# Ordering of the TensorE score and weight matmuls against the VectorE masking passes in a pipelined attention and FFN kernel written in raw Bass

A Trainium2 kernel in raw Bass, reviewed for correctness before it was run.

## The reference

~~~python
import numpy as np
import jax
import jax.numpy as jnp
def _softmax(x, axis=-1):
    return jax.nn.softmax(x, axis=axis)
def _gelu(x):
    return jax.nn.gelu(x, approximate=True)
def _silu(x):
    return jax.nn.silu(x)
def _sigmoid(x):
    return jax.nn.sigmoid(x)
def _layernorm(x, axis=-1, eps=1e-05):
    m = jnp.mean(x, axis=axis, keepdims=True)
    v = jnp.var(x, axis=axis, keepdims=True)
    return (x - m) / jnp.sqrt(v + eps)
def _scatter_add(tgt, idx, src, axis=0):
    return tgt.at[idx].add(src)
def _segment_sum(src, seg, n):
    return jax.ops.segment_sum(src, seg, n)
kernel_name = 'mk_sandwich_d1_jaxref_r8_ac9704'
def setup_inputs(seed: int=0):
    np.random.seed(seed)
    _w = jnp.asarray
    def _L0_attn_setup():
        import jax, jax.numpy as jnp
        import numpy as np
        B, T, D = (4, 128, 128)
        H, DK, DV = (16, 32, 32)
        GAMMA = 0.99
        def _xavier(key, shape, gain=0.1):
            fan_in, fan_out = shape
            lim = gain * jnp.sqrt(6.0 / (fan_in + fan_out))
            return jax.random.uniform(key, shape, jnp.float32, -lim, lim)
        def _hla_forward(x, Wq, Wk, Wv, Wo):
            Bs, Ts, _ = x.shape
            q = (x @ Wq).reshape(Bs, Ts, H, DK).transpose(1, 0, 2, 3)
            k = (x @ Wk).reshape(Bs, Ts, H, DK).transpose(1, 0, 2, 3)
            v = (x @ Wv).reshape(Bs, Ts, H, DV).transpose(1, 0, 2, 3)
            S_K0 = jnp.zeros((Bs, H, DK, DK), x.dtype)
            C_QV0 = jnp.zeros((Bs, H, DK, DV), x.dtype)
            G0 = jnp.zeros((Bs, H, DK, DV), x.dtype)
            def step(carry, qkv):
                S_K, C_QV, G = carry
                q_t, k_t, v_t = qkv
                C_prev = GAMMA * C_QV
                k_C = jnp.einsum('bhk,bhkv->bhv', k_t, C_prev)
                G = GAMMA * G + k_t[..., :, None] * k_C[..., None, :]
                S_K = GAMMA * S_K + k_t[..., :, None] * k_t[..., None, :]
                C_QV = C_prev + q_t[..., :, None] * v_t[..., None, :]
                S_C = jnp.einsum('bhij,bhjv->bhiv', S_K, C_QV)
                o_t = jnp.einsum('bhk,bhkv->bhv', q_t, S_C - G)
                return ((S_K, C_QV, G), o_t)
            _, outs = jax.lax.scan(step, (S_K0, C_QV0, G0), (q, k, v))
            out = outs.transpose(1, 0, 2, 3).reshape(Bs, Ts, H * DV)
            return out @ Wo
        key = jax.random.key(seed)
        kx, kq, kk, kv, ko = jax.random.split(key, 5)
        return {'x': jax.random.normal(kx, (B, T, D), jnp.float32), 'Wq': _xavier(kq, (D, H * DK)), 'Wk': _xavier(kk, (D, H * DK)), 'Wv': _xavier(kv, (D, H * DV)), 'Wo': _xavier(ko, (H * DV, D))}
    _L0_attn_in = _L0_attn_setup()
    def _L0_ffn_setup():
        import jax, jax.numpy as jnp
        import numpy as np
        D_IN, D_HID = (128, 512)
        def _ternary(key, shape):
            return jax.random.randint(key, shape, -1, 2).astype(jnp.float32)
        def _tlin(x, w, s):
            return jnp.einsum('bsi,oi->bso', x, w) * s
        key = jax.random.key(seed)
        ks = jax.random.split(key, 12)
        inv = lambda fan: 1.0 / np.sqrt(fan).astype(np.float32)
        return {'x': jax.random.normal(ks[0], (4, 256, D_IN), dtype=jnp.float32), 'w1_w': _ternary(ks[1], (D_HID, D_IN)), 'w1_s': jax.random.uniform(ks[2], (D_HID,), dtype=jnp.float32) * inv(D_IN), 'w2_w': _ternary(ks[3], (D_HID, D_IN)), 'w2_s': jax.random.uniform(ks[4], (D_HID,), dtype=jnp.float32) * inv(D_IN), 'h1_w': _ternary(ks[5], (D_HID, D_HID)), 'h1_s': jax.random.uniform(ks[6], (D_HID,), dtype=jnp.float32) * inv(D_HID), 'h2_w': _ternary(ks[7], (D_HID, D_HID)), 'h2_s': jax.random.uniform(ks[8], (D_HID,), dtype=jnp.float32) * inv(D_HID), 'w3_w': _ternary(ks[9], (D_IN, D_HID)), 'w3_s': jax.random.uniform(ks[10], (D_IN,), dtype=jnp.float32) * inv(D_HID)}
    _L0_ffn_in = _L0_ffn_setup()
    _d = {'L0_attn_x': _L0_attn_in['x'], 'L0_attn_Wq': _L0_attn_in['Wq'], 'L0_attn_Wk': _L0_attn_in['Wk'], 'L0_attn_Wv': _L0_attn_in['Wv'], 'L0_attn_Wo': _L0_attn_in['Wo'], 'L0_ffn_w1_w': _L0_ffn_in['w1_w'], 'L0_ffn_w1_s': _L0_ffn_in['w1_s'], 'L0_ffn_w2_w': _L0_ffn_in['w2_w'], 'L0_ffn_w2_s': _L0_ffn_in['w2_s'], 'L0_ffn_h1_w': _L0_ffn_in['h1_w'], 'L0_ffn_h1_s': _L0_ffn_in['h1_s'], 'L0_ffn_h2_w': _L0_ffn_in['h2_w'], 'L0_ffn_h2_s': _L0_ffn_in['h2_s'], 'L0_ffn_w3_w': _L0_ffn_in['w3_w'], 'L0_ffn_w3_s': _L0_ffn_in['w3_s']}
    _x0 = _d['L0_attn_x']
    _d['L0_attn_x'] = jax.random.normal(jax.random.fold_in(jax.random.key(seed), 1), (16, 512, 128), dtype=_x0.dtype)
    del _x0
    return _d
def reference(L0_attn_x, L0_attn_Wq, L0_attn_Wk, L0_attn_Wv, L0_attn_Wo, L0_ffn_w1_w, L0_ffn_w1_s, L0_ffn_w2_w, L0_ffn_w2_s, L0_ffn_h1_w, L0_ffn_h1_s, L0_ffn_h2_w, L0_ffn_h2_s, L0_ffn_w3_w, L0_ffn_w3_s):
    def _L0_attn_ref(x, Wq, Wk, Wv, Wo):
        import jax, jax.numpy as jnp
        import numpy as np
        B, T, D = (4, 128, 128)
        H, DK, DV = (16, 32, 32)
        GAMMA = 0.99
        def _xavier(key, shape, gain=0.1):
            fan_in, fan_out = shape
            lim = gain * jnp.sqrt(6.0 / (fan_in + fan_out))
            return jax.random.uniform(key, shape, jnp.float32, -lim, lim)
        def _hla_forward(x, Wq, Wk, Wv, Wo):
            Bs, Ts, _ = x.shape
            q = (x @ Wq).reshape(Bs, Ts, H, DK).transpose(1, 0, 2, 3)
            k = (x @ Wk).reshape(Bs, Ts, H, DK).transpose(1, 0, 2, 3)
            v = (x @ Wv).reshape(Bs, Ts, H, DV).transpose(1, 0, 2, 3)
            S_K0 = jnp.zeros((Bs, H, DK, DK), x.dtype)
            C_QV0 = jnp.zeros((Bs, H, DK, DV), x.dtype)
            G0 = jnp.zeros((Bs, H, DK, DV), x.dtype)
            def step(carry, qkv):
                S_K, C_QV, G = carry
                q_t, k_t, v_t = qkv
                C_prev = GAMMA * C_QV
                k_C = jnp.einsum('bhk,bhkv->bhv', k_t, C_prev)
                G = GAMMA * G + k_t[..., :, None] * k_C[..., None, :]
                S_K = GAMMA * S_K + k_t[..., :, None] * k_t[..., None, :]
                C_QV = C_prev + q_t[..., :, None] * v_t[..., None, :]
                S_C = jnp.einsum('bhij,bhjv->bhiv', S_K, C_QV)
                o_t = jnp.einsum('bhk,bhkv->bhv', q_t, S_C - G)
                return ((S_K, C_QV, G), o_t)
            _, outs = jax.lax.scan(step, (S_K0, C_QV0, G0), (q, k, v))
            out = outs.transpose(1, 0, 2, 3).reshape(Bs, Ts, H * DV)
            return out @ Wo
        return _hla_forward(x, Wq, Wk, Wv, Wo)
    def _L0_ffn_ref(x, w1_w, w1_s, w2_w, w2_s, h1_w, h1_s, h2_w, h2_s, w3_w, w3_s):
        import jax, jax.numpy as jnp
        import numpy as np
        D_IN, D_HID = (128, 512)
        def _ternary(key, shape):
            return jax.random.randint(key, shape, -1, 2).astype(jnp.float32)
        def _tlin(x, w, s):
            return jnp.einsum('bsi,oi->bso', x, w) * s
        h = jax.nn.silu(_tlin(x, w1_w, w1_s)) * _tlin(x, w2_w, w2_s)
        h = jax.nn.gelu(_tlin(h, h1_w, h1_s), approximate=False)
        h = jax.nn.gelu(_tlin(h, h2_w, h2_s), approximate=False)
        return _tlin(h, w3_w, w3_s)
    x = L0_attn_x
    x = x + _layernorm(_L0_attn_ref(_layernorm(x, axis=-1), L0_attn_Wq, L0_attn_Wk, L0_attn_Wv, L0_attn_Wo), axis=-1)
    x = x + _layernorm(_L0_ffn_ref(_layernorm(x, axis=-1), L0_ffn_w1_w, L0_ffn_w1_s, L0_ffn_w2_w, L0_ffn_w2_s, L0_ffn_h1_w, L0_ffn_h1_s, L0_ffn_h2_w, L0_ffn_h2_s, L0_ffn_w3_w, L0_ffn_w3_s), axis=-1)
    return x
_drawn_inputs = setup_inputs
def setup_inputs(seed=0):
    import zlib
    import numpy as np
    out = dict(_drawn_inputs(seed))
    spreads = {}
    factors = {}
    for name, (base, spread) in spreads.items():
        noise = np.random.default_rng([zlib.crc32(name.encode()), seed]).standard_normal(out[name].shape)
        drawn = base * np.exp(spread * noise) if base else spread * noise
        out[name] = jnp.asarray(drawn.astype(out[name].dtype))
    for name, factor in factors.items():
        out[name] = (out[name] * factor).astype(out[name].dtype)
    return out
~~~

## The kernel before

This version failed with a data race:

~~~text
PsumBankConflict: PSUM bank conflict (core 0): PE WRITE(ps_aw) and the earlier DVE READ(ps_aw) both use PSUM bank 0, partitions 0-31, and nothing orders them: the earlier instruction is DVE instruction #37 and engine PE is only synchronized with DVE instructions through #35. Two engines may not access one 2048-byte PSUM bank within the same 32-partition quadrant at the same time, reads included and whether or not their bytes overlap (here partitions 0-127 on DVE and 0-127 on PE): the bank is one single-ported RAM per partition and the hardware does not arbitrate. On trn2 the NEFF runs to completion and NRT reports TRAINIUM_NC_ERROR_TYPE_PSUM_COLLISION (NRT_EXEC_COMPLETED_WITH_ERR, code 1004), a colliding read can return corrupted data and a colliding Activation or DVE write is mostly dropped; measured for every pairing of a PE write, an Activation read or write and a DVE read or write in one block, clean across quadrants and across banks. Order the two with a semaphore wait, or put them on different banks. (neuron-cc's scheduler fences such pairs, in a pass concourse does not run; Tile serializes the accesses to each PSUM bank.)
Prior Instruction I-7898 : DVE TensorTensor out=[dt.float32@dm_set:[[1024, 128], [1, 512]]] in=[dt.float32@ps_aw_set:[[1024, 128], [128, 2], [512, 2], [1, 128]], dt.float32@dmask_set:[[128, 128], [0, 2], [0, 2], [1, 128]]] op=AluOpType.mult  update:S[scores_masked]++1
[cut]
~~~

~~~python
from contextlib import ExitStack
import numpy as np
import concourse.bass as bass
from concourse import mybir
B, T, D = 16, 512, 128
H, DK = 16, 32
HID = 512
DECAY = 0.99
EPS = 1e-5
P = 128
NG = H // 4
NC = T // P
ITEMS = NG * NC
NU = NG * (NC - 1)
NM = HID // P
F32 = mybir.dt.float32
F32R = mybir.dt.float32r
ALU = mybir.AluOpType
ACT = mybir.ActivationFunctionType
NEWTON = 1
ROOT_STEPS = 2 + 5 * NEWTON
LOAD, LN1, XT, PROJ = -14, -12, -10, -8
LOAD_RES, WO, LN2A, LN2B, XT2, W12, H1, H2, W3, LN3 = 8, 19, 20, 21, 22, 23, 25, 29, 33, 34
FIRST_LOOPED, END_LOOPED = 3, B - 1
FIRST, END = -1, B + 2
def fills(slot):
    out = []
    for kind, off in (("w3", W3), ("wo", WO), ("xt2", XT2), ("xt", XT)):
        if off % ITEMS == slot:
            out.append((kind, 0, off))
    for kind, off in (("h1", H1), ("h2", H2)):
        for m in range(NM):
            if (off + m) % ITEMS == slot:
                out.append((kind, m, off + m))
    for m in range(NM):
        if (W12 + m // 2) % ITEMS == slot:
            out += [("gate", m, W12 + m // 2), ("up", m, W12 + m // 2)]
    for g in range(NG):
        off = PROJ + 4 * g
        for n, use in enumerate([("left", 2 * g), ("right", 2 * g), ("left", 2 * g + 1),
                                 ("right", 2 * g + 1), ("kv", 2 * g), ("kv", 2 * g + 1)]):
            if (off + n // 3) % ITEMS == slot:
                out.append((*use, off + n // 3))
    return out
RING = [(s, *use) for s in range(ITEMS) for use in fills(s)]
assert len(RING) % 2 == 0
def constants():
    k = DECAY ** -np.arange(T, dtype=np.float64)
    r, t = np.arange(P)[:, None], np.arange(P)[None, :]
    tri = (r <= t).astype(np.float64)
    p_mask = np.stack([tri / k[c * P:(c + 1) * P][None, :] for c in range(NC)], 1)
    d_mask = tri * (DECAY ** (t - r).astype(np.float64) - 1.0)
    quad = np.arange(P) // DK
    right_scale = np.where((quad % 2 == 1)[:, None], k[None, :], 1.0)
    tok_kappa = k.reshape(NC, P).T
    eps_t = EPS * k.reshape(NC, P).T ** 4
    sk = np.zeros((P, 2, 2, DK))
    e = np.zeros((P, 2, DK))
    for row in range(P):
        h, part = quad[row] // 2, quad[row] % 2
        sk[row, h] = 1.0 if part == 0 else 0.0
        if part:
            sk[row, h, 0] = -1.0
        e[row, h] = 1.0
    out = {"c_tri": tri, "c_pmask": p_mask.reshape(P, NC * P), "c_dmask": d_mask,
           "c_rscale": right_scale, "c_kappa": tok_kappa, "c_eps": eps_t,
           "c_small": np.tile(np.repeat([-0.5, 1.5, EPS, 1.0], NC), (P, 1)),
           "c_sk": sk.reshape(P, -1), "c_e": e.reshape(P, -1), "c_id": np.eye(P)}
    return {n: np.ascontiguousarray(a.astype(np.float32)) for n, a in out.items()}
def build(nc, x, w_left, w_kv, w_o, w_1, w_2, h_1, h_2, w_3, f_1, f_2, f_h1, f_h2, f_3, tables, out):
    with ExitStack() as ctx:
        def sb(name, shape, dt=F32):
            return ctx.enter_context(nc.sbuf_tensor(name, shape, dt))
        def bank(name):
            return ctx.enter_context(nc.psum_tensor(name, [P, 512], F32))
        def sem(name):
            return ctx.enter_context(nc.semaphore(name))
        def halves(name, n):
            return sb(name + "_hi", [P, n], F32R), sb(name + "_lo", [P, n], F32R)
        wl, wkv = halves("wl", 8 * P), halves("wkv", 2 * 512)
        wr = halves("wr", 8 * P)
        w1, w2 = halves("w1", HID), halves("w2", HID)
        wh1, wh2 = halves("wh1", NM * HID), halves("wh2", NM * HID)
        wo = sb("wo", [P, NG, D])
        w3 = sb("w3", [P, NM, D])
        sc1, sc2, sch1, sch2 = (sb(n, [P, NM]) for n in ("sc1", "sc2", "sch1", "sch2"))
        tri, dmask = sb("tri", [P, P]), sb("dmask", [P, P])
        pmask = sb("pmask", [P, NC, P])
        rscale = sb("rscale", [P, T])
        kappa, eps_t = sb("kappa", [P, NC]), sb("eps_t", [P, NC])
        skmask = sb("skmask", [P, 2, 2 * DK])
        emask = sb("emask", [P, 2, DK])
        ident = sb("ident", [P, P])
        small, held = sb("small", [P, 4, NC]), sb("held", [P, 1])
        xin, x2 = sb("xin", [P, NC, D]), sb("x2", [P, NC, D])
        xn2 = sb("xn2", [P, NC, D])
        stats, mv = sb("stats", [P, 4, NC, 6]), sb("mv", [P, 4, NC, 2])
        rstd, newton = sb("rstd", [P, 4, NC]), sb("newton", [P, 4, NC])
        xt, xt2 = halves("xt", T), halves("xt2", T)
        left, right = sb("left", [P, NG, 2, T]), sb("right", [P, NG, 2, T])
        kn, vn = sb("kn", [P, NG, NC, P]), sb("vn", [P, NG, NC, P])
        kk = sb("kk", [P, 2, P])
        pm, dm, wt = sb("pm", [P, 2, 4, P]), sb("dm", [P, 2, 4, P]), sb("wt", [P, 2, 4, P])
        skbd = sb("skbd", [P, 2, 2, 2 * DK])
        ebd = sb("ebd", [P, 2, 2, DK])
        qpn = sb("qpn", [P, 2, 2, P])
        ot = sb("ot", [P, NG, T])
        silu = sb("silu", [P, HID])
        pre = sb("pre", [P, 2, T])
        hid, gel = halves("hid", NM * T), halves("gel", NM * T)
        gel2 = sb("gel2", [P, NM, T])
        outt = gel2[:, 0, :].rearrange("p (c d) -> p c d", c=NC)
        ps_aw = ctx.enter_context(nc.psum_tensor("ps_aw", [P, 2, 512], F32))
        ps_x, ps_o = bank("ps_x"), bank("ps_o")
        ps_sk, ps_e = bank("ps_sk"), bank("ps_e")
        ps_f = [bank("ps_f0"), bank("ps_f1")]
        aw_v = ps_aw[:].rearrange("p k (w r t) -> p w r k t", w=2, r=2)
        a_v, w_v = aw_v[:, 0], aw_v[:, 1]
        x_v = ps_x[:, 0:2 * P].rearrange("p (r t) -> p r t", r=2)
        t_v = ps_o[:, P:3 * P].rearrange("p (r t) -> p r t", r=2)
        sk_v = ps_sk[:, 0:4 * DK].rearrange("p (r f) -> p r f", r=2)
        e_v = ps_e[:, 0:2 * DK].rearrange("p (r f) -> p r f", r=2)
        f_v = [b[:].rearrange("p (c d) -> p c d", c=4) for b in ps_f]
        s_raw, s_const, s_split, s_consts = sem("raw_loaded"), sem("const_loaded"), sem("weights_split"), sem("hi_written")
        s_x, s_xr, s_out = sem("x_loaded"), sem("xres_loaded"), sem("out_stored")
        s_ln = [sem(f"ln{i}_step") for i in range(4)]
        s_xt, s_xhi, s_xlo = sem("xt_ready"), sem("xt_hi"), sem("xt_lo")
        s_xt2, s_x2hi, s_x2lo = sem("xt2_ready"), sem("xt2_hi"), sem("xt2_lo")
        s_left, s_right, s_kv = sem("left_ready"), sem("right_ready"), sem("kv_ready")
        s_leftc, s_rightc, s_kn, s_vn = sem("left_copied"), sem("right_copied"), sem("k_copied"), sem("v_copied")
        s_kk = sem("kappa_k")
        s_a, s_m = sem("scores_ready"), sem("scores_masked")
        s_xr_, s_p, s_d = sem("pd_ready"), sem("p_copied"), sem("d_copied")
        s_sk, s_skbd = sem("sk_ready"), sem("sk_spread")
        s_t, s_qpn = sem("qp_turned"), sem("qp_copied")
        s_w, s_wt = sem("weights_ready"), sem("weights_masked")
        s_o, s_ot = sem("o_ready"), sem("o_copied")
        s_e, s_ebd = sem("e_ready"), sem("e_spread")
        s_y, s_x2 = sem("y_ready"), sem("x2_added")
        s_gate, s_up, s_silu, s_h = sem("gate_ready"), sem("up_ready"), sem("silu_done"), sem("h_done")
        s_hhi, s_hlo = sem("pre_hi"), sem("pre_lo")
        s_h1, s_g1, s_h2, s_g2 = sem("h1_ready"), sem("gelu1_done"), sem("h2_ready"), sem("gelu2_done")
        s_w3, s_fin = sem("w3_ready"), sem("out_added")
        s_wr = sem("right_weights_written")
        s_root = [sem(f"ln{i}_root_step") for i in range(4)]
        def count(bb, per, index):
            return bb * per + (index + 1)
        def wait(eng, s, n):
            if not isinstance(n, int) or n > 0:
                eng.wait_ge(s, n)
        def has(it, off):
            return not isinstance(it, int) or 0 <= it - off // ITEMS < B
        def batch(it, off):
            return it - off // ITEMS
        def items(it, slot, lag):
            j = slot - lag
            bb = it if j >= 0 else it - 1
            if isinstance(bb, int) and not 0 <= bb < B:
                return None
            j %= ITEMS
            return bb, j, j // NC, j % NC
        def runs(eng, body):
            for it in range(FIRST, FIRST_LOOPED):
                body(it)
            with eng.Fori(FIRST_LOOPED, END_LOOPED) as it:
                body(it)
            for it in range(END_LOOPED, END):
                body(it)
        def freed_by(kind, n):
            return {
                "xt": [(s_xhi, 1, 0), (s_xlo, 1, 0)],
                "xt2": [(s_x2hi, 1, 0), (s_x2lo, 1, 0)],
                "left": [(s_leftc, 8, n)], "right": [(s_rightc, 8, n)],
                "kv": [(s_kn, 8, n), (s_vn, 8, n)],
                "wo": [(s_ln[1], 3, 2)], "w3": [(s_ln[3], 3, 2)],
                "gate": [(s_silu, 4, n)], "up": [(s_h, 4, n)],
                "h1": [(s_g1, 4, n)], "h2": [(s_g2, 4, n)],
            }[kind]
        def ring_place(kind, n):
            return next(i for i, u in enumerate(RING) if u[1:3] == (kind, n))
        def fill_bank(kind, n):
            return ring_place(kind, n) % 2
        def wait_bank_free(pe, it, kind, n):
            i = ring_place(kind, n)
            for back in range(2, 3 * len(RING), 2):
                turn, at = divmod(i - back, len(RING))
                _, pkind, pn, poff = RING[at]
                pit = it + turn
                if isinstance(pit, int) and not 0 <= pit - poff // ITEMS < B:
                    if pit < FIRST:
                        return
                    continue
                for s, per, index in freed_by(pkind, pn):
                    wait(pe, s, count(batch(pit, poff), per, index))
                return
        NCONST = 10 + 4 + 3
        block = ctx.enter_context(nc.Block())
        raw_names = [("left", w_left, wl, 8 * P), ("kv", w_kv, wkv, 2 * 512), ("1", w_1, w1, HID), ("2", w_2, w2, HID)] + [
            (f"h1{k}", h_1[:, k * HID:(k + 1) * HID], (wh1[0][:, k * HID:(k + 1) * HID], wh1[1][:, k * HID:(k + 1) * HID]), HID) for k in range(NM)] + [
            (f"h2{k}", h_2[:, k * HID:(k + 1) * HID], (wh2[0][:, k * HID:(k + 1) * HID], wh2[1][:, k * HID:(k + 1) * HID]), HID) for k in range(NM)]
        stage = [left[:, 0].rearrange("p a b -> p (a b)"), left[:, 1].rearrange("p a b -> p (a b)"),
                 left[:, 2].rearrange("p a b -> p (a b)")[:, 0:512], left[:, 2].rearrange("p a b -> p (a b)")[:, 512:1024],
                 left[:, 3].rearrange("p a b -> p (a b)")[:, 0:512], left[:, 3].rearrange("p a b -> p (a b)")[:, 512:1024],
                 right[:, 0].rearrange("p a b -> p (a b)")[:, 0:512], right[:, 0].rearrange("p a b -> p (a b)")[:, 512:1024],
                 right[:, 1].rearrange("p a b -> p (a b)")[:, 0:512], right[:, 1].rearrange("p a b -> p (a b)")[:, 512:1024],
                 right[:, 2].rearrange("p a b -> p (a b)")[:, 0:512], right[:, 2].rearrange("p a b -> p (a b)")[:, 512:1024]]
        raw3 = right[:, 3, 0, :].rearrange("p (m d) -> p m d", m=NM)
        row3 = right[:, 3, 1, 0:D]
        NSTAGE = len(stage)
        @block.sync
        def _(sp):
            consts = [(tri[:], "c_tri"), (dmask[:], "c_dmask"), (pmask[:].rearrange("p c t -> p (c t)"), "c_pmask"),
                      (rscale[:], "c_rscale"), (kappa[:], "c_kappa"), (eps_t[:], "c_eps"),
                      (skmask[:].rearrange("p a b -> p (a b)"), "c_sk"), (emask[:].rearrange("p a b -> p (a b)"), "c_e"),
                      (ident[:], "c_id"), (small[:].rearrange("p a b -> p (a b)"), "c_small")]
            def load(it):
                if has(it, LOAD):
                    bb = batch(it, LOAD)
                    wait(sp, s_xt, count(bb, 1, -1))
                    sp.dma_start(xin[:], x[bb].rearrange("(c p) d -> p c d", p=P)).then_inc(s_x, 16)
            def body(it):
                for slot in range(ITEMS):
                    if slot == LOAD % ITEMS and it is not FIRST:
                        load(it)
                    if slot == LOAD_RES % ITEMS and has(it, LOAD_RES):
                        bb = batch(it, LOAD_RES)
                        wait(sp, s_xt2, count(bb, 1, -1))
                        sp.dma_start(xn2[:], x[bb].rearrange("(c p) d -> p c d", p=P)).then_inc(s_xr, 16)
                    if slot == LN3 % ITEMS and has(it, LN3):
                        bb = batch(it, LN3)
                        wait(sp, s_fin, count(bb, 1, 0))
                        sp.dma_start(out[bb].rearrange("(c p) d -> p c d", p=P), outt).then_inc(s_out, 16)
            load(FIRST)
            for n, (dst, name) in enumerate(consts):
                sp.dma_start(dst, tables[name]).then_inc(s_const, 16)
            for dst, src in ((sc1, f_1), (sc2, f_2), (sch1, f_h1), (sch2, f_h2)):
                sp.dma_start(dst[:], src).then_inc(s_const, 16)
            sp.dma_start(wo[:], w_o.rearrange("(g p) d -> p g d", p=P)).then_inc(s_const, 16)
            sp.dma_start(raw3, w_3.rearrange("(m p) d -> p m d", p=P)).then_inc(s_const, 16)
            sp.dma_start(row3, f_3).then_inc(s_const, 16)
            for n, (_, src, _, _) in enumerate(raw_names):
                sp.dma_start(stage[n], src).then_inc(s_raw, 16)
            runs(sp, body)
            sp.wait_ge(s_out, 16 * B)
        @block.tensor
        def _(pe):
            mm = nc.tensor.matmul
            def three(dst, lo_hi_l, lo_hi_r, start=True, stop=True):
                (lh, ll), (rh, rl) = lo_hi_l, lo_hi_r
                mm(dst, ll, rh, start=start, stop=False)
                mm(dst, lh, rl, start=False, stop=False)
                return mm(dst, lh, rh, start=False, stop=stop)
            def scores(bb, j, g, c):
                n = count(bb, ITEMS, j)
                if c == 0:
                    wait(pe, s_leftc, count(bb, 8, 2 * g + 1))
                    wait(pe, s_rightc, count(bb, 8, 2 * g + 1))
                wait(pe, s_wt, n - 2)
                for h in range(4):
                    r, q = h // 2, 64 * (h % 2) + DK
                    m = mm(a_v[:, r, h % 2, :], left[q:q + DK, g, r, c * P:(c + 1) * P],
                           right[q:q + DK, g, r, c * P:(c + 1) * P], start=True, stop=True)
                m.then_inc(s_a, 1)
            def pd(bb, j, g, c):
                n, b2 = count(bb, ITEMS, j), j % 2
                if c == 0:
                    wait(pe, s_kn, count(bb, 8, 2 * g + 1))
                else:
                    wait(pe, s_skbd, count(bb, NU, 3 * g + c - 1))
                wait(pe, s_m, n)
                wait(pe, s_p, n - 1)
                wait(pe, s_d, n - 1)
                for r in range(2):
                    if c:
                        mm(x_v[:, r, :], skbd[:, r].rearrange("p a b -> p (a b)"), right[:, g, r, c * P:(c + 1) * P],
                           start=True, stop=False, skip_group_check=True)
                    for part, src in ((0, dm), (1, pm)):
                        for hh in range(2):
                            q, h = 64 * hh + DK * part, 2 * r + hh
                            m = mm(x_v[q:q + DK, r, :], kn[:, g, c, h * DK:(h + 1) * DK], src[:, b2, h, :],
                                   start=(c == 0), stop=True, skip_group_check=True)
                m.then_inc(s_xr_, 1)
            def update_sk(bb, j, g, c):
                u = 3 * g + c
                wait(pe, s_kk, count(bb, NU, u))
                wait(pe, s_skbd, count(bb, NU, u - 1))
                for r in range(2):
                    for hh in range(2):
                        h, q = 2 * r + hh, 64 * hh
                        kh = kn[:, g, c, h * DK:(h + 1) * DK]
                        kkh = kk[:, u % 2, h * DK:(h + 1) * DK]
                        for row, col, src in ((q, 0, kkh), (q, DK, kh), (q + DK, 0, kh), (q + DK, DK, kh)):
                            m = mm(sk_v[row:row + DK, r, col:col + DK], kh, src, start=(c == 0 and r == 0 and col == 0),
                                   stop=True, skip_group_check=True)
                m.then_inc(s_sk, 1)
            def turn_qp(bb, j, g, c):
                u = 3 * g + c
                wait(pe, s_p, count(bb, ITEMS, j))
                wait(pe, s_qpn, count(bb, NU, u - 1))
                for r in range(2):
                    m = nc.tensor.transpose(t_v[:, r, :], left[:, g, r, c * P:(c + 1) * P], ident[:])
                m.then_inc(s_t, 1)
            def weights(bb, j, g, c, newest):
                n = count(bb, ITEMS, j)
                if newest:
                    wait(pe, s_m, count(newest[0], ITEMS, newest[1]))
                wait(pe, s_p, n)
                wait(pe, s_d, n)
                wait(pe, s_wt, n - 1)
                for h in range(4):
                    r, q = h // 2, 64 * (h % 2)
                    m = mm(w_v[:, r, h % 2, :], left[q:q + 64, g, r, c * P:(c + 1) * P],
                           right[q:q + 64, g, r, c * P:(c + 1) * P], start=True, stop=True)
                m.then_inc(s_w, 1)
            def outputs(bb, j, g, c):
                n, b2 = count(bb, ITEMS, j), j % 2
                if c == 0:
                    wait(pe, s_vn, count(bb, 8, 2 * g + 1))
                else:
                    wait(pe, s_ebd, count(bb, NU, 3 * g + c - 1))
                wait(pe, s_wt, n)
                wait(pe, s_ot, n - 1)
                if c:
                    for r in range(2):
                        mm(ps_o[64 * r:64 * r + 64, 0:P], ebd[:, r].rearrange("p a b -> p (a b)"),
                           right[:, g, r, c * P:(c + 1) * P], start=True, stop=False, skip_group_check=True)
                for h in range(4):
                    m = mm(ps_o[DK * h:DK * h + DK, 0:P], vn[:, g, c, h * DK:(h + 1) * DK], wt[:, b2, h, :],
                           start=(c == 0), stop=True, skip_group_check=True)
                m.then_inc(s_o, 1)
            def update_e(bb, j, g, c):
                u = 3 * g + c
                wait(pe, s_qpn, count(bb, NU, u))
                wait(pe, s_ebd, count(bb, NU, u - 1))
                for r in range(2):
                    for hh in range(2):
                        h = 2 * r + hh
                        m = mm(e_v[64 * hh:64 * hh + 64, r, :], qpn[:, u % 2, r, 64 * hh:64 * hh + 64],
                               vn[:, g, c, h * DK:(h + 1) * DK], start=(c == 0 and r == 0), stop=True,
                               skip_group_check=True)
                m.then_inc(s_e, 1)
            def cols(pair, a, b):
                return pair[0][:, a:b], pair[1][:, a:b]
            def fill(it, kind, n, off):
                bb = batch(it, off)
                wait_bank_free(pe, it, kind, n)
                f = fill_bank(kind, n)
                dst = ps_f[f]
                if kind in ("xt", "xt2"):
                    src, s, t = (xin, s_ln[0], s_xt) if kind == "xt" else (xn2, s_ln[2], s_xt2)
                    wait(pe, s, count(bb, 3, 2))
                    for c in range(NC):
                        m = nc.tensor.transpose(f_v[f][:, c, :], src[:, c, :], ident[:])
                    m.then_inc(t, 1)
                elif kind == "left":
                    wait(pe, s_xlo, count(bb, 1, 0))
                    three(dst[:], cols(wl, n * P, (n + 1) * P), (xt[0][:], xt[1][:])).then_inc(s_left, 1)
                elif kind == "right":
                    wait(pe, s_xlo, count(bb, 1, 0))
                    three(dst[:], cols(wr, n * P, (n + 1) * P), (xt[0][:], xt[1][:])).then_inc(s_right, 1)
                elif kind == "kv":
                    wait(pe, s_xlo, count(bb, 1, 0))
                    g = n // 2
                    for i in range(2):
                        c = 2 * (n % 2) + i
                        m = three(dst[:, 256 * i:256 * i + 256], cols(xt, c * P, (c + 1) * P), cols(wkv, 256 * g, 256 * g + 256))
                    m.then_inc(s_kv, 1)
                elif kind == "wo":
                    wait(pe, s_ot, count(bb, ITEMS, ITEMS - 1))
                    for c in range(NC):
                        for g in range(NG):
                            m = mm(f_v[f][:, c, :], ot[:, g, c * P:(c + 1) * P], wo[:, g, :], start=(g == 0), stop=(g == NG - 1))
                    m.then_inc(s_y, 1)
                elif kind in ("gate", "up"):
                    wait(pe, s_x2lo, count(bb, 1, 0))
                    w, s = (w1, s_gate) if kind == "gate" else (w2, s_up)
                    three(dst[:], cols(w, n * P, (n + 1) * P), (xt2[0][:], xt2[1][:])).then_inc(s, 1)
                elif kind in ("h1", "h2"):
                    w, src, s = (wh1, hid, s_h1) if kind == "h1" else (wh2, gel, s_h2)
                    for k in range(NM):
                        if n == 0:
                            wait(pe, s_hlo, count(bb, 8, k + (4 if kind == "h2" else 0)))
                        m = three(dst[:], cols(w, k * HID + n * P, k * HID + (n + 1) * P), cols(src, k * T, (k + 1) * T),
                                  start=(k == 0), stop=(k == NM - 1))
                    m.then_inc(s, 1)
                elif kind == "w3":
                    wait(pe, s_g2, count(bb, 4, 3))
                    for c in range(NC):
                        for k in range(NM):
                            m = mm(f_v[f][:, c, :], gel2[:, k, c * P:(c + 1) * P], w3[:, k, :], start=(k == 0), stop=(k == NM - 1))
                    m.then_inc(s_w3, 1)
            def body(it):
                for slot in range(ITEMS):
                    i0, i1, i2, i3 = (items(it, slot, lag) for lag in range(4))
                    if i0:
                        scores(*i0)
                    if i1:
                        pd(*i1)
                        if i1[3] < NC - 1:
                            update_sk(*i1)
                    if i2:
                        if i2[3] < NC - 1:
                            turn_qp(*i2)
                        weights(*i2, i0)
                    if i3:
                        if i2 and i2[3] < NC - 1:
                            wait(pe, s_qpn, count(i2[0], NU, 3 * i2[2] + i2[3]))
                        outputs(*i3)
                        if i3[3] < NC - 1:
                            update_e(*i3)
                    for kind, n, off in fills(slot):
                        if has(it, off):
                            fill(it, kind, n, off)
            pe.wait_ge(s_const, 16 * NCONST)
            pe.wait_ge(s_split, 2 * NSTAGE + 1)
            pe.wait_ge(s_wr, 2)
            runs(pe, body)
        @block.scalar
        def _(act):
            fn = nc.scalar.activation
            def body(it):
                for slot in range(ITEMS):
                    i1, i2, i3 = (items(it, slot, lag) for lag in (1, 2, 3))
                    if i1:
                        bb, j, g, c = i1
                        wait(act, s_xr_, count(bb, ITEMS, j))
                        for hh in range(2):
                            q = 64 * hh + DK
                            m = fn(left[q:q + DK, g, :, c * P:(c + 1) * P], x_v[q:q + DK, :, :], ACT.Copy)
                        m.then_inc(s_p, 1)
                    if i2 and i2[3] < NC - 1:
                        bb, j, g, c = i2
                        u = 3 * g + c
                        wait(act, s_t, count(bb, NU, u))
                        wait(act, s_e, count(bb, NU, u - 2))
                        fn(qpn[:, u % 2], t_v[:, :, :], ACT.Copy).then_inc(s_qpn, 1)
                    if i3:
                        bb, j, g, c = i3
                        wait(act, s_o, count(bb, ITEMS, j))
                        if c == 0:
                            wait(act, s_y, count(bb, 1, -1))
                        fn(ot[:, g, c * P:(c + 1) * P], ps_o[:, 0:P], ACT.Copy).then_inc(s_ot, 1)
                    for kind, n, off in fills(slot):
                        if has(it, off):
                            fill(it, kind, n, off)
            def fill(it, kind, n, off):
                bb = batch(it, off)
                f = fill_bank(kind, n)
                src = ps_f[f][:]
                if kind == "xt":
                    wait(act, s_xt, count(bb, 1, 0))
                    wait(act, s_kv, count(bb, 8, -1))
                    wait(act, s_xlo, count(bb, 1, -1))
                    fn(xt[0][:], src, ACT.Copy).then_inc(s_xhi, 1)
                elif kind == "xt2":
                    wait(act, s_xt2, count(bb, 1, 0))
                    wait(act, s_up, count(bb, 4, -1))
                    wait(act, s_x2lo, count(bb, 1, -1))
                    fn(xt2[0][:], src, ACT.Copy).then_inc(s_x2hi, 1)
                elif kind == "left":
                    g = n // 2
                    wait(act, s_left, count(bb, 8, n))
                    wait(act, s_w, count(bb, ITEMS, 4 * g + 3 - ITEMS))
                    fn(left[:, g, n % 2, :], src, ACT.Copy).then_inc(s_leftc, 1)
                elif kind == "kv":
                    g = n // 2
                    wait(act, s_kv, count(bb, 8, n))
                    wait(act, s_xr_, count(bb, ITEMS, 4 * g + 3 - ITEMS))
                    v = src.rearrange("p (i k d) -> p i k d", i=2, k=2)
                    c = 2 * (n % 2)
                    fn(kn[:, g, c:c + 2, :], v[:, :, 0, :], ACT.Copy).then_inc(s_kn, 1)
                elif kind == "gate":
                    wait(act, s_gate, count(bb, 4, n))
                    wait(act, s_h, count(bb, 4, n - 1))
                    fn(silu[:], src, ACT.Silu, scale=sc1[:, n:n + 1]).then_inc(s_silu, 1)
                elif kind == "h1":
                    wait(act, s_h1, count(bb, 4, n))
                    wait(act, s_hlo, count(bb, 8, 4 + n - 2))
                    fn(pre[:, n % 2, :], src, ACT.Gelu, scale=sch1[:, n:n + 1]).then_inc(s_g1, 1)
                elif kind == "h2":
                    wait(act, s_h2, count(bb, 4, n))
                    wait(act, s_out, 16 * count(bb, 1, -1))
                    fn(gel2[:, n, :], src, ACT.Gelu, scale=sch2[:, n:n + 1]).then_inc(s_g2, 1)
            act.wait_ge(s_raw, 16 * NSTAGE)
            act.wait_ge(s_const, 16 * NCONST)
            for n, (_, _, (hi, lo), _) in enumerate(raw_names):
                fn(hi[:], stage[n], ACT.Copy).then_inc(s_consts, 1)
            act.wait_ge(s_split, 2 * NSTAGE + 1)
            for src, dst in zip(wl, wr):
                q_cols = src[:].bitcast(F32).rearrange("p (h k d) -> p h k d", k=2, d=DK)[:, :, 0:1, :]
                fn(dst[:].rearrange("p (h k d) -> p h k d", k=2, d=DK), q_cols.to_broadcast([P, H, 2, DK]),
                   ACT.Copy).then_inc(s_wr, 1)
            runs(act, body)
        @block.vector
        def _(dve):
            tt, ts = nc.vector.tensor_tensor, nc.vector.tensor_scalar
            def per_head(m):
                return m.unsqueeze(1).unsqueeze(1).to_broadcast([P, 2, 2, P])
            def pairs(tile):
                return tile.rearrange("p (r k) t -> p r k t", r=2)
            def normalise(which, bb, src, dst):
                s = s_ln[which]
                for c in range(NC):
                    m = nc.vector.bn_stats(stats[:, which, c, :], src(c))
                m.then_inc(s, 1)
                wait(dve, s, count(bb, 3, 0))
                nc.vector.tensor_copy(held[:], small[:, 0, 0:1])
                for c in range(NC):
                    m = nc.vector.bn_aggr(mv[:, which, c, :], stats[:, which, c, :])
                m.then_inc(s, 1)
                wait(dve, s_root[which], count(bb, ROOT_STEPS, ROOT_STEPS - 1))
                for c in range(NC):
                    m = ts(dst[:, c, :], src(c), mv[:, which, c, 0:1], rstd[:, which, c:c + 1], ALU.subtract, ALU.mult)
                m.then_inc(s, 1)
            def body(it):
                for slot in range(ITEMS):
                    i0, i1, i2, i3 = (items(it, slot, lag) for lag in range(4))
                    if i0:
                        bb, j, g, c = i0
                        n = count(bb, ITEMS, j)
                        wait(dve, s_a, n)
                        wait(dve, s_xr_, n - 2)
                        tt(pairs(pm[:, j % 2]), a_v, per_head(pmask[:, c, :]), ALU.mult)
                        tt(pairs(dm[:, j % 2]), a_v, per_head(dmask[:]), ALU.mult).then_inc(s_m, 1)
                    if i1:
                        bb, j, g, c = i1
                        wait(dve, s_xr_, count(bb, ITEMS, j))
                        for hh in range(2):
                            q = 64 * hh
                            m = nc.vector.tensor_copy(right[q:q + DK, g, :, c * P:(c + 1) * P], x_v[q:q + DK, :, :])
                        m.then_inc(s_d, 1)
                        if c < NC - 1:
                            wait(dve, s_sk, count(bb, NU, 3 * g + c))
                            for r in range(2):
                                m = tt(skbd[:, r], sk_v[:, r, :].unsqueeze(1).to_broadcast([P, 2, 2 * DK]), skmask[:], ALU.mult)
                            m.then_inc(s_skbd, 1)
                    if i2:
                        bb, j, g, c = i2
                        n = count(bb, ITEMS, j)
                        wait(dve, s_w, n)
                        wait(dve, s_o, n - 2)
                        tt(pairs(wt[:, j % 2]), w_v, per_head(tri[:]), ALU.mult).then_inc(s_wt, 1)
                    if i3 and i3[3] < NC - 1:
                        bb, j, g, c = i3
                        wait(dve, s_e, count(bb, NU, 3 * g + c))
                        for r in range(2):
                            m = tt(ebd[:, r], e_v[:, r, :].unsqueeze(1).to_broadcast([P, 2, DK]), emask[:], ALU.mult)
                        m.then_inc(s_ebd, 1)
                    if slot == LN1 % ITEMS and has(it, LN1):
                        bb = batch(it, LN1)
                        wait(dve, s_x, 16 * count(bb, 1, 0))
                        normalise(0, bb, lambda c: xin[:, c, :], xin)
                    if slot == LN2A % ITEMS and has(it, LN2A):
                        bb = batch(it, LN2A)
                        wait(dve, s_y, count(bb, 1, 0))
                        wait(dve, s_fin, count(bb, 1, -1))
                        f = fill_bank("wo", 0)
                        normalise(1, bb, lambda c: f_v[f][:, c, :], x2)
                    if slot == LN2B % ITEMS and has(it, LN2B):
                        bb = batch(it, LN2B)
                        wait(dve, s_x2, count(bb, 1, 0))
                        normalise(2, bb, lambda c: x2[:, c, :], xn2)
                    if slot == LN3 % ITEMS and has(it, LN3):
                        bb = batch(it, LN3)
                        wait(dve, s_w3, count(bb, 1, 0))
                        f = fill_bank("w3", 0)
                        normalise(3, bb, lambda c: f_v[f][:, c, :], outt)
                    for kind, n, off in fills(slot):
                        if has(it, off):
                            fill(it, kind, n, off)
            def fill(it, kind, n, off):
                bb = batch(it, off)
                f = fill_bank(kind, n)
                src = ps_f[f][:]
                if kind in ("xt", "xt2"):
                    hi, lo = xt if kind == "xt" else xt2
                    wait(dve, s_xhi if kind == "xt" else s_x2hi, count(bb, 1, 0))
                    tt(lo[:], src, hi[:].bitcast(F32), ALU.subtract).then_inc(s_xlo if kind == "xt" else s_x2lo, 1)
                elif kind == "right":
                    g = n // 2
                    wait(dve, s_right, count(bb, 8, n))
                    wait(dve, s_o, count(bb, ITEMS, 4 * g + 3 - ITEMS))
                    tt(right[:, g, n % 2, :], src, rscale[:], ALU.mult).then_inc(s_rightc, 1)
                elif kind == "kv":
                    g = n // 2
                    wait(dve, s_kn, count(bb, 8, n))
                    wait(dve, s_o, count(bb, ITEMS, 4 * g + 3 - ITEMS))
                    v = src.rearrange("p (i k d) -> p i k d", i=2, k=2)
                    c = 2 * (n % 2)
                    tt(vn[:, g, c:c + 2, :], v[:, :, 1, :], kappa[:, c:c + 2].unsqueeze(2).to_broadcast([P, 2, P]),
                       ALU.mult).then_inc(s_vn, 1)
                elif kind == "up":
                    wait(dve, s_up, count(bb, 4, n))
                    wait(dve, s_silu, count(bb, 4, n))
                    wait(dve, s_hlo, count(bb, 8, n - 2))
                    nc.vector.scalar_tensor_tensor(out=pre[:, n % 2, :], in0=src, scalar=sc2[:, n:n + 1], in1=silu[:],
                                                   op0=ALU.mult, op1=ALU.mult).then_inc(s_h, 1)
            dve.wait_ge(s_raw, 16 * NSTAGE)
            for n, (_, _, (hi, lo), _) in enumerate(raw_names):
                dve.wait_ge(s_consts, n + 1)
                tt(lo[:], stage[n], hi[:].bitcast(F32), ALU.subtract).then_inc(s_split, 2)
            dve.wait_ge(s_const, 16 * NCONST)
            tt(w3[:], raw3, row3.unsqueeze(1).to_broadcast([P, NM, D]), ALU.mult).then_inc(s_split, 1)
            dve.wait_ge(s_split, 2 * NSTAGE + 1)
            runs(dve, body)
        @block.gpsimd
        def _(pool):
            tt = nc.gpsimd.tensor_tensor
            def root(which, bb):
                s, step = s_root[which], iter(range(ROOT_STEPS))
                v, y, z = mv[:, which, :, 1], rstd[:, which, :], newton[:, which, :]
                wait(pool, s_ln[which], count(bb, 3, 1))
                def then(ins):
                    i = next(step)
                    ins.then_inc(s, 1)
                    if i < ROOT_STEPS - 1:
                        wait(pool, s, count(bb, ROOT_STEPS, i))
                minus_half, three_halves, eps = (small[:, i, :] for i in range(3))
                then(tt(v, v, eps_t[:] if which == 1 else eps, ALU.add))
                then(tt(y, v, minus_half, ALU.pow))
                for _ in range(NEWTON):
                    then(tt(z, y, y, ALU.mult))
                    then(tt(z, z, v, ALU.mult))
                    then(tt(z, z, minus_half, ALU.mult))
                    then(tt(z, z, three_halves, ALU.add))
                    then(tt(y, y, z, ALU.mult))
            def body(it):
                for slot in range(ITEMS):
                    for which, off in enumerate((LN1, LN2A, LN2B, LN3)):
                        if slot == off % ITEMS and has(it, off):
                            root(which, batch(it, off))
                    i0 = items(it, slot, 0)
                    if i0 and i0[3] < NC - 1:
                        bb, j, g, c = i0
                        u = 3 * g + c
                        wait(pool, s_kn, count(bb, 8, 2 * g + c // 2))
                        wait(pool, s_sk, count(bb, NU, u - 2))
                        tt(kk[:, u % 2, :], kn[:, g, c, :], kappa[:, c:c + 1].to_broadcast([P, P]), ALU.mult).then_inc(s_kk, 1)
                    if slot == LN2A % ITEMS and has(it, LN2A):
                        bb = batch(it, LN2A)
                        wait(pool, s_ln[1], count(bb, 3, 2))
                        wait(pool, s_xr, 16 * count(bb, 1, 0))
                        tt(x2[:], x2[:], xn2[:], ALU.add).then_inc(s_x2, 1)
                    if slot == LN3 % ITEMS and has(it, LN3):
                        bb = batch(it, LN3)
                        wait(pool, s_ln[3], count(bb, 3, 2))
                        tt(outt, outt, x2[:], ALU.add).then_inc(s_fin, 1)
                    for kind, n, off in fills(slot):
                        if kind in ("up", "h1") and has(it, off):
                            bb = batch(it, off)
                            i = n + (4 if kind == "h1" else 0)
                            (hi, lo), made, used = (hid, s_h, s_h1) if kind == "up" else (gel, s_g1, s_h2)
                            hi, lo = (y[:, n * T:(n + 1) * T] for y in (hi, lo))
                            wait(pool, made, count(bb, 4, n))
                            wait(pool, used, count(bb, 4, -1))
                            wait(pool, s_hlo, count(bb, 8, i - 8))
                            tt(hi, pre[:, n % 2, :], small[:, 3, 0:1].to_broadcast([P, T]), ALU.mult).then_inc(s_hhi, 1)
                            wait(pool, s_hhi, count(bb, 8, i))
                            tt(lo, pre[:, n % 2, :], hi.bitcast(F32), ALU.subtract).then_inc(s_hlo, 1)
            pool.wait_ge(s_const, 16 * NCONST)
            runs(pool, body)
def kernel(**inputs):
    import concourse.bacc as bacc
    from concourse.bass_utils import run_bass_kernel_spmd
    a = {n.removeprefix("L0_"): np.asarray(v) for n, v in inputs.items()}
    wq, wk, wv = (a[f"attn_W{n}"].reshape(D, H, DK) for n in "qkv")
    arrays = {
        "x": a["attn_x"],
        "w_left": np.stack([wq, wk], 2).reshape(D, 8 * P),
        "w_kv": np.stack([wk.reshape(D, NG, P), wv.reshape(D, NG, P)], 2).reshape(D, 2 * 512),
        "w_o": a["attn_Wo"],
        "w_1": a["ffn_w1_w"].T, "w_2": a["ffn_w2_w"].T,
        "h_1": a["ffn_h1_w"].T.reshape(NM, P, HID).transpose(1, 0, 2).reshape(P, NM * HID),
        "h_2": a["ffn_h2_w"].T.reshape(NM, P, HID).transpose(1, 0, 2).reshape(P, NM * HID),
        "w_3": a["ffn_w3_w"].T,
        "f_1": a["ffn_w1_s"].reshape(NM, P).T, "f_2": a["ffn_w2_s"].reshape(NM, P).T,
        "f_h1": a["ffn_h1_s"].reshape(NM, P).T, "f_h2": a["ffn_h2_s"].reshape(NM, P).T,
        "f_3": np.broadcast_to(a["ffn_w3_s"][None, :], (P, D)),
    }
    arrays = {n: np.ascontiguousarray(v) for n, v in arrays.items()}
    names = list(arrays)
    arrays |= constants()
    nc = bacc.Bacc("TRN2", target_bir_lowering=False, num_devices=1)
    aps = {n: nc.dram_tensor(n, v.shape, F32, kind="ExternalInput").ap() for n, v in arrays.items()}
    out = nc.dram_tensor("out", (B, T, D), F32, kind="ExternalOutput").ap()
    build(nc, *[aps[n] for n in names], {n: v for n, v in aps.items() if n.startswith("c_")}, out)
    r = run_bass_kernel_spmd(nc, [arrays], core_ids=[0])
    return r.results[0]["out"]
~~~

## The change

The kernel runs a linear-attention layer and a gated FFN for 16 batches as one software pipeline, with hand-written semaphores between the five engines. Each PSUM bank of `ps_aw` holds a score half and a weight half, so TensorE must not write either half while VectorE reads the other. The edit makes `scores` wait until the previous item's scores have been masked (`s_m`) and until the last issued weights have been masked (`s_wt`, now `n - 3`). This orders every use of the two shared banks without holding the pipeline back on work that comes later in the same slot.

~~~diff
--- before.py
+++ after.py
@@ -254,9 +254,10 @@
                 n = count(bb, ITEMS, j)
                 if c == 0:
                     wait(pe, s_leftc, count(bb, 8, 2 * g + 1))
                     wait(pe, s_rightc, count(bb, 8, 2 * g + 1))
-                wait(pe, s_wt, n - 2)
+                wait(pe, s_m, n - 1)
+                wait(pe, s_wt, n - 3)
                 for h in range(4):
                     r, q = h // 2, 64 * (h % 2) + DK
                     m = mm(a_v[:, r, h % 2, :], left[q:q + DK, g, r, c * P:(c + 1) * P],
                            right[q:q + DK, g, r, c * P:(c + 1) * P], start=True, stop=True)
~~~

## The check

The check is the build for the chip, then a run in the instruction-level simulator with its race detector on. The run must end, and the outputs must be finite and agree with the reference within bounds. The ways it can end:

A. it passes
B. a data race: two accesses to the same memory (SBUF, PSUM or DRAM) that nothing orders, a PSUM bank conflict among them
C. a semaphore race: a wait that different increments can meet, or an increment or clear that is not ordered with a wait and can change what the wait sees
D. deadlock or hang: instructions wait on each other for ever, whether the build finds the cycle, the simulator stops, or the run times out
E. NaN or inf turns up in an output or on the way
F. wrong values: finite, but they differ from the reference by more than the check allows
G. a read of memory that was never written or still holds another tile's data, or an access out of bounds
H. the build refuses the kernel: no space, an operand or instruction that the hardware rules do not allow, or a check of the builder such as low-precision accumulation
I. the chip stops the program with an error

## The review, before the run

Notation: slot `s` of trip 0 runs `scores(j=s)`, `pd(s-1)`, `turn_qp(s-2)`, `weights(s-2)` and `outputs(s-3)` on PE, and `n = j + 1`.

**`ps_aw`, the changed place.** Bank k holds both `a_v` and `w_v` for heads of parity k.
- Before `scores(n)`, the latest DVE reads are `dm` of item n-1 and `wt` of item n-3, because `weights(n-3)` ran one slot earlier. `wait(pe, s_m, n - 1)` and `wait(pe, s_wt, n - 3)` cover exactly those. `s_m` is on `dm`, which follows `pm` in DVE order.
- `weights(n-2)` waits for `s_m` of `newest` and for `s_wt` n-3. In the drain, where `newest` is None, `pd` has already waited for the last `s_m`. This is safe.
- The old `n - 2` asked for weights issued later in the same PE slot. The new value does not, so no cycle remains here.

**Progress through slots 0 to 4.** `weights(0)` in slot 2 needs `s_m` 3, and DVE gives it after `s_a` 3 and `s_xr_` 1. `scores(3)` needs `s_wt` 1, given in DVE slot 2. `outputs(0)` needs `s_qpn` 2, given by ACT in slot 3 after `turn_qp(1)`. No deadlock was found.

**Other banks.**
- `ps_x`: ACT reads quadrants 1 and 3, DVE reads 0 and 2. PE rewrites it after `s_p` and `s_d` n-1. Safe.
- `ps_sk`, `ps_e`: rewritten only after `s_skbd` or `s_ebd` u-1. Safe.
- `ps_f`: `wait_bank_free` waits for the consumers of the fill two places back, and ACT and DVE reads of one fill are chained by `s_xhi`, `s_x2hi` or `s_kn`. Safe.
- Row tiles: heads on different row groups write different banks in `scores` and `weights`. Safe.

**`ps_o`, the place that deserves least trust.** One bank holds the output in columns 0:128 and the transposes `t_v` in 128:384. PE writes both parts and ACT reads both.
- `outputs` after the `t_v` read is covered: `body` waits for `s_qpn` of `i2`, and `outputs` waits for `s_ot` n-1.
- The reverse is not covered. `turn_qp` waits only for `s_p` of its item and `s_qpn` of u-1. It has no wait on `s_ot`.

Work out slot 4 of trip 0. ACT slot 3 issues in order: the `left` copy of j=2 (`s_p` becomes 3), `qpn` of j=1 (`s_qpn` becomes 2), then `fn(ot[:, g, c * P:(c + 1) * P], ps_o[:, 0:P], ACT.Copy)` for j=0.

PE slot 4 waits as follows before it reaches `turn_qp(j=2)`:
- `scores(4)`: `s_leftc` 4, `s_rightc` 4, `s_m` 4, `s_wt` 2.
- `pd(3)`: `s_skbd` 3, `s_m` 4, `s_p` 3, `s_d` 3.
- `turn_qp(2)`: `s_p` 3, `s_qpn` 2.

The latest ACT instruction this proves complete is `qpn` of j=1, the one just before the `ot` read. The DVE increments involved depend on no later ACT work. Trip 0 has no fills in slots 2 and 3 (`w3` and `wo` belong to earlier batches), so no ACT fill adds an edge. The `s_ot` 1 wait comes only in `outputs(1)`, after the transpose.

PE therefore writes `ps_o` on partitions 0-127 with no order against ACT's read of the same bank on 0-127. The columns are disjoint, but the Trainium skill's PSUM page says the conflict is judged per bank and 32-partition quadrant. The detector reports on missing order, so whichever runs first in simulated time is reported.

**SBUF reuse.** `pm`/`dm` wait for `s_xr_` n-2, `wt` for `s_o` n-2, `kk` for `s_sk` u-2, and `qpn` for `s_e` u-2. All match the two-deep buffers.

**Accumulation flags.** `pd` finishes r=0 before r=1 clears the bits. `sk_v` and `e_v` start once per quadrant on the first chunk. Safe.

**Build and numerics.** The edit adds one semaphore wait and changes one count; the previous version already built and ran into the simulator.

Chances: A 3, B 92, C 1, D 2, E 0.3, F 1, G 0.3, H 0.3, I 0.1.

Forecast: B

## The result

The version failed with a data race.

~~~text
PsumBankConflict: PSUM bank conflict (core 0): PE WRITE(ps_o) and the earlier Activation READ(ps_o) both use PSUM bank 3, partitions 0-31, and nothing orders them: the earlier instruction is Activation instruction #36 and engine PE is only synchronized with Activation instructions through #35. Two engines may not access one 2048-byte PSUM bank within the same 32-partition quadrant at the same time, reads included and whether or not their bytes overlap (here partitions 0-127 on Activation and 0-127 on PE): the bank is one single-ported RAM per partition and the hardware does not arbitrate. On trn2 the NEFF runs to completion and NRT reports TRAINIUM_NC_ERROR_TYPE_PSUM_COLLISION (NRT_EXEC_COMPLETED_WITH_ERR, code 1004), a colliding read can return corrupted data and a colliding Activation or DVE write is mostly dropped; measured for every pairing of a PE write, an Activation read or write and a DVE read or write in one block, clean across quadrants and across banks. Order the two with a semaphore wait, or put them on different banks. (neuron-cc's scheduler fences such pairs, in a pass concourse does not run; Tile serializes the accesses to each PSUM bank.)
Prior Instruction I-6782 : ACT Activation wait:S[o_ready]>=1 out=[dt.float32@ot_set:[[2048, 128], [1, 128]]] in=[dt.float32@ps_o_set:[[512, 128], [1, 128]], 0, 1, 0] func=ActivationFunctionType.Copy  update:S[o_copied]++1
Current Instruction I-428 :  PE Matmult wait:S[qp_copied]>=2 out=[dt.float32@ps_o_set+128:[[512, 128], [1, 128]]] in=[dt.float32@ident_set:[[128, 128], [1, 128]], dt.float32@left_set+256:[[4096, 128], [1, 128]]] start_tensor_calc=True stop_tensor_calc=True is_transpose=True tile_size=(128, 128) tile_position=(0, 0) 
~~~

## The repair

A later version passed the same check. Against the failing version:

~~~diff
--- before.py
+++ after.py
@@ -20,12 +20,12 @@
 NEWTON = 1
 ROOT_STEPS = 2 + 5 * NEWTON
 LOAD, LN1, XT, PROJ = -14, -12, -10, -8
-LOAD_RES, WO, LN2A, LN2B, XT2, W12, H1, H2, W3, LN3 = 8, 19, 20, 21, 22, 23, 25, 29, 33, 34
+LOAD_RES, WO, LN2A, LN2B, XT2, W12, H1, H2, W3, LN3 = 8, 19, 19, 20, 21, 22, 24, 28, 32, 32
 FIRST_LOOPED, END_LOOPED = 3, B - 1
 FIRST, END = -1, B + 2
 def fills(slot):
     out = []
-    for kind, off in (("w3", W3), ("wo", WO), ("xt2", XT2), ("xt", XT)):
+    for kind, off in (("xt2", XT2), ("xt", XT)):
         if off % ITEMS == slot:
             out.append((kind, 0, off))
     for kind, off in (("h1", H1), ("h2", H2)):
@@ -41,6 +41,9 @@
                                  ("right", 2 * g + 1), ("kv", 2 * g), ("kv", 2 * g + 1)]):
             if (off + n // 3) % ITEMS == slot:
                 out.append((*use, off + n // 3))
+    for kind, off in (("w3", W3), ("wo", WO)):
+        if off % ITEMS == slot:
+            out.append((kind, 0, off))
     return out
 RING = [(s, *use) for s in range(ITEMS) for use in fills(s)]
 assert len(RING) % 2 == 0
@@ -298,6 +301,7 @@
                 u = 3 * g + c
                 wait(pe, s_p, count(bb, ITEMS, j))
                 wait(pe, s_qpn, count(bb, NU, u - 1))
+                wait(pe, s_ot, count(bb, ITEMS, j) - 2)
                 for r in range(2):
                     m = nc.tensor.transpose(t_v[:, r, :], left[:, g, r, c * P:(c + 1) * P], ident[:])
                 m.then_inc(s_t, 1)
@@ -551,24 +555,24 @@
                         bb = batch(it, LN1)
                         wait(dve, s_x, 16 * count(bb, 1, 0))
                         normalise(0, bb, lambda c: xin[:, c, :], xin)
+                    if slot == LN2B % ITEMS and has(it, LN2B):
+                        bb = batch(it, LN2B)
+                        wait(dve, s_x2, count(bb, 1, 0))
+                        normalise(2, bb, lambda c: x2[:, c, :], xn2)
+                    for kind, n, off in fills(slot):
+                        if has(it, off):
+                            fill(it, kind, n, off)
                     if slot == LN2A % ITEMS and has(it, LN2A):
                         bb = batch(it, LN2A)
                         wait(dve, s_y, count(bb, 1, 0))
                         wait(dve, s_fin, count(bb, 1, -1))
                         f = fill_bank("wo", 0)
                         normalise(1, bb, lambda c: f_v[f][:, c, :], x2)
-                    if slot == LN2B % ITEMS and has(it, LN2B):
-                        bb = batch(it, LN2B)
-                        wait(dve, s_x2, count(bb, 1, 0))
-                        normalise(2, bb, lambda c: x2[:, c, :], xn2)
                     if slot == LN3 % ITEMS and has(it, LN3):
                         bb = batch(it, LN3)
                         wait(dve, s_w3, count(bb, 1, 0))
                         f = fill_bank("w3", 0)
                         normalise(3, bb, lambda c: f_v[f][:, c, :], outt)
-                    for kind, n, off in fills(slot):
-                        if has(it, off):
-                            fill(it, kind, n, off)
             def fill(it, kind, n, off):
                 bb = batch(it, off)
                 f = fill_bank(kind, n)
@@ -627,9 +631,6 @@
                     then(tt(y, y, z, ALU.mult))
             def body(it):
                 for slot in range(ITEMS):
-                    for which, off in enumerate((LN1, LN2A, LN2B, LN3)):
-                        if slot == off % ITEMS and has(it, off):
-                            root(which, batch(it, off))
                     i0 = items(it, slot, 0)
                     if i0 and i0[3] < NC - 1:
                         bb, j, g, c = i0
@@ -637,6 +638,9 @@
                         wait(pool, s_kn, count(bb, 8, 2 * g + c // 2))
                         wait(pool, s_sk, count(bb, NU, u - 2))
                         tt(kk[:, u % 2, :], kn[:, g, c, :], kappa[:, c:c + 1].to_broadcast([P, P]), ALU.mult).then_inc(s_kk, 1)
+                    for which, off in enumerate((LN1, LN2A, LN2B, LN3)):
+                        if slot == off % ITEMS and has(it, off):
+                            root(which, batch(it, off))
                     if slot == LN2A % ITEMS and has(it, LN2A):
                         bb = batch(it, LN2A)
                         wait(pool, s_ln[1], count(bb, 3, 2))
~~~

## Which parts matter

Each of these was run through the same check:

- the repair without its part at lines 630 to 640 (from `for which, off in enumerate((LN1, LN2A, LN2B, LN3)):`) of the failing version: passed the check
- only the part of the repair at lines 301 to 301 (from `for r in range(2):`) of the failing version: deadlocked ("DeadlockException: Deadlock detected! / simulate(): machine quiescent with 12 timeline(s) still parked — deadlock: /   core 0 I-10152: parked on SemWait { wait: SyncWait { sync_type: semaphore, id: 110, ant_name: Some("ln3_step"), wait_mode: sem_ge_imm, wait_value: Some(2), wait_reg: None }, receive_overhead_ns: 35 }")
- only the part of the repair at lines 554 to 563 (from `if slot == LN2A % ITEMS and has(it, LN2A):`) of the failing version: failed with a data race ("RaceCondition: Single-core race (core 0) / WRITE(xt_lo) without proper synchronization with prior op WRITE(xt_lo) which is DVE instruction #27, but this WRITE is only synchronized with DVE instructions through #26. / Prior Instruction I-7959 : DVE TensorTensor wait:S[xt_hi]>=1 out=[dt.float32r@xt_lo_set:[[512, 128], [1, 512]]] in=[dt.float32@ps_f0_set:[[512, 128], [1, 512]], dt.float32@xt_hi_set:[[512, 128], [1, 512]]] op=AluOpType.subtract  update:S[xt_lo]++1")
- only the part of the repair at lines 569 to 571 (from `for kind, n, off in fills(slot):`) of the failing version: deadlocked ("DeadlockException: Deadlock detected! / simulate(): machine quiescent with 33 timeline(s) still parked — deadlock: /   core 0 I-146: parked on DeviceAcquire { device: Engine { engine: PE, component: WAIT_STAGE }, role: OTHER, parts: DeviceParts { mask: 65535, mode: 0 } }")
- the repair without its part at lines 23 to 23 (from `LOAD_RES, WO, LN2A, LN2B, XT2, W12, H1, H2, W3, LN3 = 8, 19, 20, 21, 2`) of the failing version: deadlocked ("DeadlockException: Deadlock detected! / simulate(): machine quiescent with 12 timeline(s) still parked — deadlock: /   core 0 I-10059: parked on SemWait { wait: SyncWait { sync_type: semaphore, id: 108, ant_name: Some("ln1_step"), wait_mode: sem_ge_imm, wait_value: Some(2), wait_reg: None }, receive_overhead_ns: 35 }")
- the repair without its part at lines 28 to 44 (from `for kind, off in (("w3", W3), ("wo", WO), ("xt2", XT2), ("xt", XT)):`) of the failing version: deadlocked ("DeadlockException: Deadlock detected! / simulate(): machine quiescent with 13 timeline(s) still parked — deadlock: /   core 0 I-10139: parked on SemWait { wait: SyncWait { sync_type: semaphore, id: 110, ant_name: Some("ln3_step"), wait_mode: sem_ge_imm, wait_value: Some(2), wait_reg: None }, receive_overhead_ns: 35 }")

## Why

**The fault.** Bank `ps_o` has two uses: `outputs` writes columns 0:128, and `turn_qp` writes transposes into `t_v`, columns 128:384. ScalarE reads both parts. In the failing version `turn_qp` waits only for

`wait(pe, s_p, count(bb, ITEMS, j))` and `wait(pe, s_qpn, count(bb, NU, u - 1))`.

The edit did not touch them: they are the same in the version before. Neither covers the read `fn(ot[:, g, c * P:(c + 1) * P], ps_o[:, 0:P], ACT.Copy)`.

**How the message comes about.** The prior instruction waits `S[o_ready]>=1`, so it is the `ot` copy of item 0 of batch 0, issued by ACT in slot 3 of trip 0. The current one is a transpose reading `left_set+256` after `S[qp_copied]>=2`. That is `turn_qp` with j=2, g=0, c=2, r=0, in PE slot 4.

ACT slot 3 issues the `left` copy of j=2 (`s_p` 3), then the `qpn` copy of j=1 (`s_qpn` 2), then the `ot` copy of j=0. PE has waited for the second, which by this order is #35, and for nothing on the third, #36. PE's own wait on `s_ot` comes later in slot 4, in `outputs(1)`. The columns differ but the bank and partitions are the same.

**The line that removes it.** `wait(pe, s_ot, count(bb, ITEMS, j) - 2)` in `turn_qp`. The last `outputs` PE issued before this transpose was that of item n-2, one slot earlier. For j=2 the wait is `s_ot >= 1`, exactly the missing edge. It is a real order between the engines. With this part alone the run no longer stops at the conflict.

**A second fault behind it.** That run deadlocks with a wait on `ln3_step` for 2, which is Pool's `root(3)` for batch 0. The cycle below is worked out from the code.
- With the old offsets, slot 1 fills in the order `w3`, `right` 5, `kv` 4, `kv` 5, at ring places 4 to 7. `kv` 4 shares bank 0 with `w3`.
- In trip 2, PE's `kv` 4 fill waits for `s_ln[3]` step 3 of batch 0, given by `normalise(3, ...)`.
- DVE runs that in slot 2, after its slot 1 fills. Its `kv` 4 fill waits for `s_kn` from ACT, ACT waits for `s_kv`, and PE would give `s_kv` only after the blocked fill.

Pool is only a victim.

**The lines that cure the deadlock.** Three parts act together: `w3` and `wo` become the last fills of their slot, LN2A and LN3 move into that same slot, and DVE runs them after its fills. PE then has no later fill in that slot.
- Without the change at line 23 the run deadlocks on `ln1_step`. DVE's slot 4 `right` 6 fill now precedes LN2A, while PE's `right` 6 needs the bank that `wo` holds.
- Without lines 28 to 44 it deadlocks on `ln3_step`. `w3` leads slot 0 and `right` 4 needs its bank.

**What is irrelevant or uninformative.** Moving Pool's `root` below the `kk` product is not needed: the repair passes without it. The lone runs of lines 554 to 563 and 569 to 571 are artefacts of the split: the first leaves two DVE fill loops and so writes `xt_lo` twice, the second leaves none.

The edit under review, `s_m` n-1 and `s_wt` n-3, stays in the passing version, and no conflict on `ps_aw` was reported there.

**Not settled.** The full repair without the `s_ot` wait was not run, nor was the repair without both DVE parts, so the need for the DVE order rests on the code. The parked instruction shown is only one of 12, so the deadlock cycle rests on the code.

## On a chip

Yes, if the two accesses overlap in time: the Trainium skill's PSUM page says a TensorE write against a ScalarE read in one bank and quadrant raises `PSUM_COLLISION`, even at disjoint columns, and that colliding reads mostly return wrong data. Nothing shown tells how often they would overlap in this kernel. The deadlock behind it would also hang a chip, since it is a cycle of semaphore waits in the code.

## The review in hindsight

The review was right, down to the instructions. The deciding step was to treat `ps_o` as one bank with two uses and check both directions: "`turn_qp` waits only for `s_p` of its item and `s_qpn` of u-1. It has no wait on `s_ot`." It then listed ACT slot 3 in order and found the last proven instruction to be the one just before the `ot` copy, which is the tool's #35 against #36.

There is a real flaw elsewhere. "`ps_f`: `wait_bank_free` waits for the consumers of the fill two places back" was closed as safe for races, which stands, but "No deadlock was found" rested on slots 0 to 4 of trip 0, where no `w3` or `wo` fill runs. Writing out the ring for slot 1 (`w3`, `right` 5, `kv` 4) and comparing it with LN3 in slot 2 would have shown the cycle of trip 2. It did not change the forecast because the race comes first.

A small slip: `w3` lies in slot 1, not in slot 2 or 3. The conclusion drawn from it stands.

## What to carry to other kernels

When one PSUM bank holds two tensors, list every writer and reader of the bank and check each ordered pair in both directions. A wait on one reader says nothing about the same engine's next instruction. After a bank conflict is fixed, check the other shared banks, because the run stops at the first fault. In a fill ring, check that the work that frees a bank precedes, on its own engine, any work that waits for the next fill of that bank, and do so at least in the first trip where all stages are active.
